# Attention 1 heads: finer interleaving of the row-maximum pieces with the score and value matmuls on the tensor engine, with the vector engine's reduction order changed to match

A Trainium2 kernel in raw Bass, reviewed for correctness before it was run.

## The reference

~~~python
import numpy as np
import jax
import jax.numpy as jnp
def _softmax(x, axis=-1):
    return jax.nn.softmax(x, axis=axis)
def _gelu(x):
    return jax.nn.gelu(x, approximate=True)
def _silu(x):
    return jax.nn.silu(x)
def _sigmoid(x):
    return jax.nn.sigmoid(x)
def _layernorm(x, axis=-1, eps=1e-05):
    m = jnp.mean(x, axis=axis, keepdims=True)
    v = jnp.var(x, axis=axis, keepdims=True)
    return (x - m) / jnp.sqrt(v + eps)
def _scatter_add(tgt, idx, src, axis=0):
    return tgt.at[idx].add(src)
def _segment_sum(src, seg, n):
    return jax.ops.segment_sum(src, seg, n)
kernel_name = 'mk_seq_preln_d2_jaxref_r8_88265c'
def setup_inputs(seed: int=0):
    np.random.seed(seed)
    _w = jnp.asarray
    def _L0_attn_setup():
        import jax, jax.numpy as jnp
        import numpy as np
        BATCH, SEQ, HIDDEN = (2, 512, 512)
        HEADS, HEAD_DIM, BLOCK = (32, 128, 32)
        LAYER_IDX, N_LAYERS = (1, 32)
        EPS = 1e-05
        def _decays():
            base = 1.0 / 2.0 ** (8.0 / HEADS)
            exponent = jnp.arange(HEADS, dtype=jnp.float32) + 1.0
            factor = 1.0 - LAYER_IDX / (N_LAYERS - 1 + 1e-05) + 1e-05
            slope = (base ** exponent * factor)[:, None, None]
            r = jnp.arange(BLOCK, dtype=jnp.float32) + 1.0
            q_decay = jnp.exp(-slope * r[:, None])
            k_decay = jnp.exp(-slope * (BLOCK - r)[:, None])
            diff = r[:, None] - r[None, :]
            diag = slope[None] * diff[None, None]
            diag = jnp.where(diag >= 0, -diag, -jnp.inf)
            diag_decay = jnp.exp(diag)
            block_decay = jnp.exp(-slope * BLOCK)
            return (q_decay, k_decay, diag_decay, block_decay)
        key = jax.random.key(seed)
        ks = jax.random.split(key, 5)
        s = 0.02
        return {'hidden_states': jax.random.normal(ks[0], (BATCH, SEQ, HIDDEN), jnp.float32), 'qkv_w': jax.random.normal(ks[1], (3 * HEADS * HEAD_DIM, HIDDEN), jnp.float32) * s, 'out_w': jax.random.normal(ks[2], (HIDDEN, HEADS * HEAD_DIM), jnp.float32) * s, 'gate_w': jax.random.normal(ks[3], (HEADS * HEAD_DIM, HIDDEN), jnp.float32) * s, 'norm_w': jnp.ones((HEADS * HEAD_DIM,), jnp.float32)}
    _L0_attn_in = _L0_attn_setup()
    def _L0_ffn_setup():
        import jax, jax.numpy as jnp
        import numpy as np
        DIM = 512
        HID = 1376
        R = 16
        SCALING = 32.0 / 16.0
        def _lora_linear(x, w, a, b):
            base = jnp.einsum('bsd,od->bso', x, w)
            low = jnp.einsum('bsr,or->bso', jnp.einsum('bsd,rd->bsr', x, a), b)
            return base + low * SCALING
        key = jax.random.key(seed)
        ks = jax.random.split(key, 10)
        s_in = 1.0 / np.sqrt(DIM)
        s_hid = 1.0 / np.sqrt(HID)
        return {'x': jax.random.normal(ks[0], (4, 256, DIM), jnp.float32), 'w1': jax.random.normal(ks[1], (HID, DIM), jnp.float32) * s_in, 'w3': jax.random.normal(ks[2], (HID, DIM), jnp.float32) * s_in, 'w2': jax.random.normal(ks[3], (DIM, HID), jnp.float32) * s_hid, 'lora_A1': jax.random.normal(ks[4], (R, DIM), jnp.float32) * s_in, 'lora_B1': jax.random.normal(ks[5], (HID, R), jnp.float32) * 0.02, 'lora_A3': jax.random.normal(ks[6], (R, DIM), jnp.float32) * s_in, 'lora_B3': jax.random.normal(ks[7], (HID, R), jnp.float32) * 0.02, 'lora_A2': jax.random.normal(ks[8], (R, HID), jnp.float32) * s_hid, 'lora_B2': jax.random.normal(ks[9], (DIM, R), jnp.float32) * 0.02}
    _L0_ffn_in = _L0_ffn_setup()
    def _L1_attn_setup():
        import jax, jax.numpy as jnp
        import numpy as np
        import math
        D_MODEL = 512
        N_HEADS = 32
        HEAD_DIM = D_MODEL // N_HEADS
        CLIP_QKV = 8.0
        ALIBI_BIAS_MAX = 8
        LN_EPS = 1e-05
        def _alibi_slopes(total_num_heads: int, alibi_bias_max: int) -> jnp.ndarray:
            next_p2 = 2 ** math.ceil(math.log2(total_num_heads))
            m = jnp.arange(1, next_p2 + 1, dtype=jnp.float32) * (alibi_bias_max / next_p2)
            slopes = 1.0 / jnp.power(2.0, m)
            if next_p2 != total_num_heads:
                slopes = jnp.concatenate([slopes[1::2], slopes[::2]])[:total_num_heads]
            return slopes
        def _layer_norm(x, w, b):
            mu = jnp.mean(x, axis=-1, keepdims=True)
            var = jnp.var(x, axis=-1, keepdims=True)
            return (x - mu) * jax.lax.rsqrt(var + LN_EPS) * w + b
        key = jax.random.key(seed)
        k0, k1, k2 = jax.random.split(key, 3)
        B, S = (2, 256)
        return {'hidden_states': jax.random.normal(k0, (B, S, D_MODEL), dtype=jnp.float32), 'w_qkv': jax.random.normal(k1, (3 * D_MODEL, D_MODEL), dtype=jnp.float32) * 0.02, 'q_ln_w': jnp.ones((D_MODEL,), jnp.float32), 'q_ln_b': jnp.zeros((D_MODEL,), jnp.float32), 'k_ln_w': jnp.ones((D_MODEL,), jnp.float32), 'k_ln_b': jnp.zeros((D_MODEL,), jnp.float32), 'w_out': jax.random.normal(k2, (D_MODEL, D_MODEL), dtype=jnp.float32) * 0.02}
    _L1_attn_in = _L1_attn_setup()
    def _L1_ffn_setup():
        import jax, jax.numpy as jnp
        import numpy as np
        B, S, D, F = (4, 256, 512, 2048)
        key = jax.random.key(seed)
        k = jax.random.split(key, 5)
        scale_in = 1.0 / np.sqrt(D)
        scale_out = 1.0 / np.sqrt(F)
        return {'input': jax.random.normal(k[0], (B, S, D), dtype=jnp.float32), 'inter_w': jax.random.normal(k[1], (D, F), dtype=jnp.float32) * scale_in, 'inter_b': jax.random.normal(k[2], (F,), dtype=jnp.float32) * 0.02, 'output_w': jax.random.normal(k[3], (F, D), dtype=jnp.float32) * scale_out, 'output_b': jax.random.normal(k[4], (D,), dtype=jnp.float32) * 0.02}
    _L1_ffn_in = _L1_ffn_setup()
    _d = {'L0_attn_hidden_states': _L0_attn_in['hidden_states'], 'L0_attn_qkv_w': _L0_attn_in['qkv_w'], 'L0_attn_out_w': _L0_attn_in['out_w'], 'L0_attn_gate_w': _L0_attn_in['gate_w'], 'L0_attn_norm_w': _L0_attn_in['norm_w'], 'L0_ffn_w1': _L0_ffn_in['w1'], 'L0_ffn_w3': _L0_ffn_in['w3'], 'L0_ffn_w2': _L0_ffn_in['w2'], 'L0_ffn_lora_A1': _L0_ffn_in['lora_A1'], 'L0_ffn_lora_B1': _L0_ffn_in['lora_B1'], 'L0_ffn_lora_A3': _L0_ffn_in['lora_A3'], 'L0_ffn_lora_B3': _L0_ffn_in['lora_B3'], 'L0_ffn_lora_A2': _L0_ffn_in['lora_A2'], 'L0_ffn_lora_B2': _L0_ffn_in['lora_B2'], 'L1_attn_w_qkv': _L1_attn_in['w_qkv'], 'L1_attn_q_ln_w': _L1_attn_in['q_ln_w'], 'L1_attn_q_ln_b': _L1_attn_in['q_ln_b'], 'L1_attn_k_ln_w': _L1_attn_in['k_ln_w'], 'L1_attn_k_ln_b': _L1_attn_in['k_ln_b'], 'L1_attn_w_out': _L1_attn_in['w_out'], 'L1_ffn_inter_w': _L1_ffn_in['inter_w'], 'L1_ffn_inter_b': _L1_ffn_in['inter_b'], 'L1_ffn_output_w': _L1_ffn_in['output_w'], 'L1_ffn_output_b': _L1_ffn_in['output_b']}
    _x0 = _d['L0_attn_hidden_states']
    _d['L0_attn_hidden_states'] = jax.random.normal(jax.random.fold_in(jax.random.key(seed), 1), (1, 1024, 512), dtype=_x0.dtype)
    del _x0
    return _d
def reference(L0_attn_hidden_states, L0_attn_qkv_w, L0_attn_out_w, L0_attn_gate_w, L0_attn_norm_w, L0_ffn_w1, L0_ffn_w3, L0_ffn_w2, L0_ffn_lora_A1, L0_ffn_lora_B1, L0_ffn_lora_A3, L0_ffn_lora_B3, L0_ffn_lora_A2, L0_ffn_lora_B2, L1_attn_w_qkv, L1_attn_q_ln_w, L1_attn_q_ln_b, L1_attn_k_ln_w, L1_attn_k_ln_b, L1_attn_w_out, L1_ffn_inter_w, L1_ffn_inter_b, L1_ffn_output_w, L1_ffn_output_b):
    def _L0_attn_ref(hidden_states, qkv_w, out_w, gate_w, norm_w):
        import jax, jax.numpy as jnp
        import numpy as np
        BATCH, SEQ, HIDDEN = (2, 512, 512)
        HEADS, HEAD_DIM, BLOCK = (32, 128, 32)
        LAYER_IDX, N_LAYERS = (1, 32)
        EPS = 1e-05
        def _decays():
            base = 1.0 / 2.0 ** (8.0 / HEADS)
            exponent = jnp.arange(HEADS, dtype=jnp.float32) + 1.0
            factor = 1.0 - LAYER_IDX / (N_LAYERS - 1 + 1e-05) + 1e-05
            slope = (base ** exponent * factor)[:, None, None]
            r = jnp.arange(BLOCK, dtype=jnp.float32) + 1.0
            q_decay = jnp.exp(-slope * r[:, None])
            k_decay = jnp.exp(-slope * (BLOCK - r)[:, None])
            diff = r[:, None] - r[None, :]
            diag = slope[None] * diff[None, None]
            diag = jnp.where(diag >= 0, -diag, -jnp.inf)
            diag_decay = jnp.exp(diag)
            block_decay = jnp.exp(-slope * BLOCK)
            return (q_decay, k_decay, diag_decay, block_decay)
        b, s, _ = hidden_states.shape
        h, d, bs = (HEADS, HEAD_DIM, BLOCK)
        nb = s // bs
        q_decay, k_decay, diag_decay, block_decay = _decays()
        qkv = jax.nn.silu(hidden_states @ qkv_w.T)
        qkv = qkv.reshape(b, s, h, 3, d)
        q = jnp.moveaxis(qkv[:, :, :, 0], 2, 1)
        k = jnp.moveaxis(qkv[:, :, :, 1], 2, 1)
        v = jnp.moveaxis(qkv[:, :, :, 2], 2, 1)
        def to_blocks(x):
            return jnp.moveaxis(x.reshape(b, h, nb, bs, d), 2, 0)
        qb, kb, vb = (to_blocks(q), to_blocks(k), to_blocks(v))
        def step(kv, blk):
            cq, ck, cv = blk
            scores = jnp.einsum('bhnd,bhmd->bhnm', cq, ck) * diag_decay
            intra = jnp.einsum('bhnm,bhmd->bhnd', scores, cv)
            inter = jnp.einsum('bhnd,bhde->bhne', cq * q_decay, kv)
            kv_next = kv * block_decay + jnp.einsum('bhnd,bhne->bhde', ck * k_decay, cv)
            return (kv_next, intra + inter)
        kv0 = jnp.zeros((b, h, d, d), hidden_states.dtype)
        _, out_blocks = jax.lax.scan(step, kv0, (qb, kb, vb))
        attn = jnp.moveaxis(out_blocks, 0, 2)
        attn = attn.reshape(b, h, s, d).transpose(0, 2, 1, 3).reshape(b, s, h * d)
        xf = attn.astype(jnp.float32)
        xf = xf * jax.lax.rsqrt(jnp.mean(xf * xf, axis=-1, keepdims=True) + EPS)
        normed = norm_w * xf.astype(attn.dtype)
        gate = jax.nn.sigmoid(hidden_states @ gate_w.T)
        return gate * normed @ out_w.T
    def _L0_ffn_ref(x, w1, w3, w2, lora_A1, lora_B1, lora_A3, lora_B3, lora_A2, lora_B2):
        import jax, jax.numpy as jnp
        import numpy as np
        DIM = 512
        HID = 1376
        R = 16
        SCALING = 32.0 / 16.0
        def _lora_linear(x, w, a, b):
            base = jnp.einsum('bsd,od->bso', x, w)
            low = jnp.einsum('bsr,or->bso', jnp.einsum('bsd,rd->bsr', x, a), b)
            return base + low * SCALING
        h1 = _lora_linear(x, w1, lora_A1, lora_B1)
        h3 = _lora_linear(x, w3, lora_A3, lora_B3)
        g = jax.nn.silu(h1) * h3
        return _lora_linear(g, w2, lora_A2, lora_B2)
    def _L1_attn_ref(hidden_states, w_qkv, q_ln_w, q_ln_b, k_ln_w, k_ln_b, w_out):
        import jax, jax.numpy as jnp
        import numpy as np
        import math
        D_MODEL = 512
        N_HEADS = 32
        HEAD_DIM = D_MODEL // N_HEADS
        CLIP_QKV = 8.0
        ALIBI_BIAS_MAX = 8
        LN_EPS = 1e-05
        def _alibi_slopes(total_num_heads: int, alibi_bias_max: int) -> jnp.ndarray:
            next_p2 = 2 ** math.ceil(math.log2(total_num_heads))
            m = jnp.arange(1, next_p2 + 1, dtype=jnp.float32) * (alibi_bias_max / next_p2)
            slopes = 1.0 / jnp.power(2.0, m)
            if next_p2 != total_num_heads:
                slopes = jnp.concatenate([slopes[1::2], slopes[::2]])[:total_num_heads]
            return slopes
        def _layer_norm(x, w, b):
            mu = jnp.mean(x, axis=-1, keepdims=True)
            var = jnp.var(x, axis=-1, keepdims=True)
            return (x - mu) * jax.lax.rsqrt(var + LN_EPS) * w + b
        B, S, D = hidden_states.shape
        qkv = jnp.einsum('bsd,ed->bse', hidden_states, w_qkv)
        qkv = jnp.clip(qkv, -CLIP_QKV, CLIP_QKV)
        q, k, v = jnp.split(qkv, 3, axis=-1)
        q = _layer_norm(q, q_ln_w, q_ln_b)
        k = _layer_norm(k, k_ln_w, k_ln_b)
        q = q.reshape(B, S, N_HEADS, HEAD_DIM)
        k = k.reshape(B, S, N_HEADS, HEAD_DIM)
        v = v.reshape(B, S, N_HEADS, HEAD_DIM)
        scale = HEAD_DIM ** (-0.5)
        scores = jnp.einsum('bqhd,bkhd->bhqk', q, k) * scale
        pos = jnp.arange(S)
        rel = pos[None, :] - pos[:, None]
        slopes = _alibi_slopes(N_HEADS, ALIBI_BIAS_MAX)
        bias = slopes[:, None, None] * rel.astype(jnp.float32)
        causal = rel <= 0
        scores = jnp.where(causal[None, None], scores + bias[None], -jnp.inf)
        probs = jax.nn.softmax(scores, axis=-1)
        attn = jnp.einsum('bhqk,bkhd->bqhd', probs, v).reshape(B, S, D)
        return jnp.einsum('bsd,ed->bse', attn, w_out)
    def _L1_ffn_ref(input, inter_w, inter_b, output_w, output_b):
        import jax, jax.numpy as jnp
        import numpy as np
        B, S, D, F = (4, 256, 512, 2048)
        h = jax.nn.gelu(jnp.einsum('bsd,df->bsf', input, inter_w) + inter_b, approximate=True)
        out = jnp.einsum('bsf,fd->bsd', h, output_w) + output_b
        return out
    x = L0_attn_hidden_states
    x = x + _L0_attn_ref(_layernorm(x, axis=-1), L0_attn_qkv_w, L0_attn_out_w, L0_attn_gate_w, L0_attn_norm_w)
    x = x + _L0_ffn_ref(_layernorm(x, axis=-1), L0_ffn_w1, L0_ffn_w3, L0_ffn_w2, L0_ffn_lora_A1, L0_ffn_lora_B1, L0_ffn_lora_A3, L0_ffn_lora_B3, L0_ffn_lora_A2, L0_ffn_lora_B2)
    x = x + _L1_attn_ref(_layernorm(x, axis=-1), L1_attn_w_qkv, L1_attn_q_ln_w, L1_attn_q_ln_b, L1_attn_k_ln_w, L1_attn_k_ln_b, L1_attn_w_out)
    x = x + _L1_ffn_ref(_layernorm(x, axis=-1), L1_ffn_inter_w, L1_ffn_inter_b, L1_ffn_output_w, L1_ffn_output_b)
    return x
_drawn_inputs = setup_inputs
def setup_inputs(seed=0):
    import zlib
    import numpy as np
    out = dict(_drawn_inputs(seed))
    spreads = {'L0_attn_norm_w': (1.0, 0.2),
     'L1_attn_q_ln_w': (1.0, 0.6),
     'L1_attn_q_ln_b': (0.0, 0.8),
     'L1_attn_k_ln_w': (1.0, 0.6),
     'L1_attn_k_ln_b': (0.0, 0.8)}
    factors = {'L1_ffn_inter_b': 6.651, 'L1_ffn_output_b': 4.647}
    for name, (base, spread) in spreads.items():
        noise = np.random.default_rng([zlib.crc32(name.encode()), seed]).standard_normal(out[name].shape)
        drawn = base * np.exp(spread * noise) if base else spread * noise
        out[name] = jnp.asarray(drawn.astype(out[name].dtype))
    for name, factor in factors.items():
        out[name] = (out[name] * factor).astype(out[name].dtype)
    return out
~~~

## The kernel before

This version passed the check below.

Parts that the change does not touch are left out, as marked.

~~~python
import concourse.bass as bass
from concourse import mybir
from contextlib import ExitStack
F32 = mybir.dt.float32
F32R = mybir.dt.float32r
BF16 = mybir.dt.bfloat16
ALU = mybir.AluOpType
ACT = mybir.ActivationFunctionType
AX = mybir.AxisListType
P = 128
T = 1024
NT = T // P
D = 512
KT = D // P
BANK = 512
EPS = 1e-5
H0, DH0 = 32, 128
G4 = 4
NG = H0 // G4
NC = T // P
CST = 2 * P + 2
W4 = 4 * 512
F0 = 1376
NF0 = -(-F0 // P)
LR = 96
LORA_SCALE = 2.0
H1, DH1 = 32, 16
CLIP = 8.0
# ... lines 29 to 35 left out
class Sems:
# ... lines 37 to 39 left out
    def __call__(self, name):
        if name not in self._known:
            self._known[name] = self._nc.alloc_semaphore(name=f"{self._stage}_{name}")
# ... lines 43 to 46 left out
def ln_vector(nc, dve, s, b, x_ready=None):
    ahead = 3
    def stats(t):
        if x_ready is not None:
# ... lines 51 to 53 left out
        nc.vector.bn_aggr(b["meanvar"][:, t, :], b["stats"][:, t, :]).then_inc(s("ln_meanvar"), 1)
    for t in range(ahead):
        stats(t)
    for t in range(NT):
        if t + ahead < NT:
            stats(t + ahead)
        dve.wait_ge(s("ln_hi"), t + 1)
        nc.vector.tensor_tensor(b["xh_l"][:, :, t * P:(t + 1) * P],
# ... lines 62 to 98 left out
def stage_attention0(nc, top, x_dram, wqkgv, wout, cst_dram, normw_dram):
    ctx = ExitStack()
    with ctx:
        def sb(name, shape, dt=F32):
            return ctx.enter_context(nc.sbuf_tensor(f"a0_{name}", shape, dt))
        s = Sems(nc, ctx, "a0")
        ps = ctx.enter_context(nc.psum_tensor("a0_ps", [P, 8, BANK], F32))
        flat = ps[:, :, :].rearrange("p b c -> p (b c)")
        UNIT = [flat[:, 0:1024], flat[:, 1024:2048]]
        TU = flat[:, 2048:3072]
        SC = flat[:, 3072:4096]
# ... lines 110 to 129 left out
        x_again = v_nat
        early = [v_nat[:, 4 * i:4 * i + 4, :].rearrange("p a b -> p (a b)") for i in range(2)]
        b = dict(top, ps=ps, xh_h=xh_h, xh_l=xh_l, xn=gt[:, :].rearrange("p (a b) -> p a b", a=2))
        ident = top["ident"]
        heads_of = lambda ap: ap.rearrange("p (c q) -> p c q", c=NC)
        block = ctx.enter_context(nc.Block())
        PROJ = [0, 7, 10, 13]
        Q_UNIT, K_UNIT, G_UNIT = [0, 1, 0, 1], [1, 0, 1, 0], [0, 1, 0, 1]
        @block.sync
        def _(sp):
# ... lines 140 to 143 left out
            def load_weights(g, j, split=None):
                sp.wait_ge(s("w_ready"), g * G4 + j if split is None else split)
                sp.dma_start(raw[:, 0:W4], wqkgv[g, j]).then_inc(s("raw_in"), 16)
            def load_out(g, j):
# ... lines 148 to 150 left out
            for j in (1, 2):
                sp.dma_start(early[j - 1], wqkgv[0, j]).then_inc(s(f"early_in{j}"), 16)
            load_weights(0, 3, 1)
            for j in range(2):
# ... lines 155 to 173 left out
        def _(pool):
# ... lines 175 to 192 left out
            def split_first(part):
# ... lines 194 to 198 left out
                last = nc.gpsimd.tensor_tensor(w_l[:, 0, w], raw[:, w], w_h[:, 0, w], ALU.subtract)
                last.then_inc(s("first_split" if part < 3 else "w_ready"), 1)
            for t in range(NT):
                ln_gpsimd(nc, pool, s, b, t)
# ... lines 203 to 207 left out
            def step(g, j, more):
                pool.wait_ge(s("proj_done"), 16 * g + [7, 10, 13, 16][j])
                if more:
                    split_weights(g + 1, j)
                pool.wait_ge(s("out_done"), 8 * g + (4 if j >= 2 else 0))
                split_out(g, j)
            for j in range(G4):
# ... lines 215 to 224 left out
        def _(act):
# ... lines 226 to 230 left out
            def step(g, j, first):
# ... lines 232 to 242 left out
                if j == 0:
                    for i in range(4):
                        act.wait_ge(s("proj_done"), done + 3 + i)
                        nc.scalar.activation(v_nat[:, 2 * i:2 * i + 2, :].rearrange("p a b -> p (a b)"),
                                             UNIT[i % 2], ACT.Silu).then_inc(s("v_ready"), 1)
                act.wait_ge(s("proj_done"), done + (7 if j == 0 else 3))
                if not first:
                    act.wait_ge(s("gated"), n)
# ... lines 251 to 258 left out
        def _(dve):
# ... lines 260 to 263 left out
            for j in (1, 2):
                dve.wait_ge(s(f"early_in{j}"), 16)
                nc.vector.tensor_copy(w_h[:, j, :], early[j - 1]).then_inc(s("early_hi"), 1)
                dve.wait_ge(s("early_hi"), j)
                nc.vector.tensor_tensor(w_l[:, j, :], early[j - 1], w_h[:, j, :], ALU.subtract
                                        ).then_inc(s("w_ready"), 1)
            dve.wait_ge(s("nw_in"), 16)
# ... lines 271 to 274 left out
            def states(n, jp):
                dve.wait_ge(s("updates_done"), n)
                nc.vector.tensor_copy(state[:, 0, :], TU[:, 0:P]).then_inc(s("state_step"), 1)
                for c in range(1, NC - 1):
                    dve.wait_ge(s("state_step"), (NC - 2) * (n - 1) + c)
                    nc.vector.scalar_tensor_tensor(
                        out=state[:, c, :], in0=state[:, c - 1, :], scalar=cst[:, jp % 2, CST - 1:CST],
                        in1=TU[:, c * P:(c + 1) * P], op0=ALU.mult, op1=ALU.add
                    ).then_inc(s("state_step" if c < NC - 2 else "state_done"), 1)
            def gate(n, jp, pairs):
                nwcol = nw_half[:, n - 1:n] if isinstance(n, int) else nw_half[:, bass.ds(n - 1, 1)]
                dve.wait_ge(s("gate_ready"), n)
                dve.wait_ge(s("squared"), n)
# ... lines 288 to 305 left out
            def step(g, j, first):
# ... lines 307 to 313 left out
                nc.vector.tensor_tensor(heads_of(qdT[:, :]), heads_of(qT[:, :]),
                                        cst[:, j % 2:j % 2 + 1, P:2 * P].to_broadcast([P, NC, P]), ALU.mult
                                        ).then_inc(s("q_decayed"), 1)
                if j == 2 or (j == 0 and not first):
                    add_out(2 * g - (j == 0))
                dve.wait_ge(s("keys_turned"), n + 1)
# ... lines 320 to 345 left out
        def _(pe):
# ... lines 347 to 417 left out
            def step(g, j, first, group0):
# ... lines 419 to 422 left out
                if not first:
                    if j in (0, 2):
                        pe.wait_ge(s("k_ready"), n)
                    elif j == 1 and group0:
                        pe.wait_ge(s("v_ready"), 4)
                    else:
                        pe.wait_ge(s("out_added"), 8 * g + (-1 if j == 1 else 3))
                project(Q_UNIT[j], j, 0, first)
                if not first:
                    update(n, jp)
                    if j in (0, 2) or (j == 1 and group0):
                        pe.wait_ge(s("gate_ready"), n)
                    else:
                        pe.wait_ge(s("out_added"), 8 * g + (0 if j == 1 else 4))
                else:
                    pe.wait_ge(s("first_split"), 2)
                project(K_UNIT[j], j, 512)
                if not first:
                    attend(n, jp)
                if j == 0:
# ... lines 443 to 451 left out
                    pe.wait_ge(s("v_ready"), n + 3)
                else:
                    pe.wait_ge(s("q_ready"), n + 1)
                project(G_UNIT[j], j, 1024)
                if j == 0 and not first:
                    output_pair(2 * g - 1, n, "v_ready", n + 4)
                if j == 2:
# ... lines 459 to 474 left out
def stage_ffn0(nc, top, w1_dram, w3_dram, w2_dram, lora_a_dram, lora_b2_dram):
    ctx = ExitStack()
    with ctx:
        def sb(name, shape, dt=F32):
            return ctx.enter_context(nc.sbuf_tensor(f"f0_{name}", shape, dt))
        s = Sems(nc, ctx, "f0")
        ps = ctx.enter_context(nc.psum_tensor("f0_ps", [P, 8, BANK], F32))
        H1, H3, DELTA, OUT = ps[:, 0, :], ps[:, 1, :], ps[:, 2, :], 4
        xh_h, xh_l = sb("xh_h", [P, KT, T], F32R), sb("xh_l", [P, KT, T], F32R)
        WC = 512 + P
# ... lines 485 to 500 left out
        LO = slice(32, 64)
        LO_S = slice(64, 96)
        flat = lambda ap: ap.rearrange("p a b -> p (a b)")
        w_dram = {1: w1_dram, 3: w3_dram, 2: w2_dram}
        FREED = {1: "w1_split", 3: "w3_split", 2: "w2_merged"}
# ... lines 506 to 628 left out
        def _(pe):
# ... lines 630 to 670 left out
            for half in range(2):
                n0 = half * NF0
                step(n0, half, False if half else None, True)
                if half:
                    pe.wait_ge(s("out_added"), 4)
# ... lines 676 to 679 left out
def stage_attention1(nc, top, a):
    ctx = ExitStack()
    with ctx:
        def sb(name, shape, dt=F32):
            return ctx.enter_context(nc.sbuf_tensor(f"a1_{name}", shape, dt))
# ... lines 685 to 691 left out
def attention1_qkv(nc, top, q2, k2, v1, w_dram, ln_dram):
    ctx = ExitStack()
    with ctx:
        def sb(name, shape, dt=F32):
            return ctx.enter_context(nc.sbuf_tensor(f"a1q_{name}", shape, dt))
        s = Sems(nc, ctx, "a1q")
        ps = ctx.enter_context(nc.psum_tensor("a1q_ps", [P, 8, BANK], F32))
# ... lines 699 to 702 left out
        R = 4
        FIRST = 3
# ... lines 705 to 709 left out
        QK = 2 * NT
# ... lines 711 to 773 left out
        def _(dve):
# ... lines 775 to 785 left out
            for m in range(3 * NT):
                r = m % R
                dve.wait_ge(s("proj_done"), m + 1)
                if m < QK:
# ... lines 790 to 796 left out
                    nc.vector.bn_aggr(mv[:, r, :], st[:, r, :]).then_inc(s("stats"), 1)
                else:
                    nc.vector.tensor_scalar(v1[:, m % NT, :, 0:DH1], by_head(ps[:, m % 8, :]), CLIP, -CLIP,
                                            ALU.min, ALU.max).then_inc(s("clipped"), 1)
# ... lines 801 to 808 left out
        def _(pe):
# ... lines 810 to 824 left out
            for m in range(FIRST, 3 * NT):
                if m < NT:
                    ln_tensor(nc, pe, s, b, range(m + 1, min(m + 2, NT)))
                    pe.wait_ge(s("ln_lo"), m + 1)
                else:
                    pe.wait_ge(s("w_split"), KT * (m // NT + 1))
                    pe.wait_ge(s("clipped"), m - 7)
                for k in range(KT):
                    part(m, k)
QROW = 4 * DH1
MAXROW = QROW + 2 * NT
ROWS = 96
BIG = 1e30
def attention1_heads(nc, top, q2, k2, v1, attn, a):
    ctx = ExitStack()
    with ctx:
        def sb(name, shape, dt=F32):
            return ctx.enter_context(nc.sbuf_tensor(f"a1h_{name}", shape, dt))
        s = Sems(nc, ctx, "a1h")
        ps = ctx.enter_context(nc.psum_tensor("a1h_ps", [P, 8, BANK], F32))
        two = lambda i: ps[:, i:i + 2, :].rearrange("p a b -> p (a b)")
        S = [two(0), two(2)]
        M = [ps[:, 4, :], ps[:, 5, :]]
        R = [ps[:, 0, :], ps[:, 2, :]]
        O = two(6)
# ... lines 850 to 852 left out
        QT = [sb(f"QT{i}", [ROWS, T], F32R) for i in range(4)]
# ... lines 854 to 866 left out
        AUG = slice(QROW, ROWS)
        GROUPS = H1 // 4
        PIECES = [(t, 0, (t + 1) * P) for t in range(4)]
        for t in range(4, NT):
            PIECES += [(t, 0, BANK), (t, 1, (t - 3) * P)]
        NP = len(PIECES)
        mbank = lambda k: M[1 - k % 2]
        def at(i, w):
            return slice(i * w, (i + 1) * w) if isinstance(i, int) else bass.ds(i * w, w)
        def gather_pair(engine, p):
            src = q2[:, :, at(p, 64)].rearrange("p t (a d) -> p t a d", d=DH1)
# ... lines 878 to 885 left out
            sp.dma_start(slope[AUG, :], a["a1_slope"]).then_inc(s("const_in"), 16)
            sp.dma_start(maskf[:, :, :], a["a1_mask"]).then_inc(s("const_in"), 16)
            def max_row(i, e):
                sp.wait_ge(s("crow_ready"), i + 1)
                sp.dma_start(QT[e][MAXROW:MAXROW + 1, :].bitcast(F32).rearrange("o (t q) -> o t q", t=NT),
                             crow[:, e % 2, :].bitcast(F32)).then_inc(s(f"max_in{e % 2}"), 16)
            with sp.Fori(0, GROUPS) as g:
                for e in range(4):
                    max_row(4 * g + e, e)
        @block.gpsimd
        def _(pool):
            pool.wait_ge(s("const_in"), 48)
            def gather(p, pp, first, second):
                if not first:
                    pool.wait_ge(s("turned"), 2 * p)
                if not first:
                    gather_pair(nc.gpsimd, p)
                if not (first or second):
                    pool.wait_ge(s("scored"), 8 * (2 * p - 2))
                for h in range(2):
                    if not first:
                        pool.wait_ge(s("gathered"), 4 * p + 4)
                    nc.gpsimd.tensor_tensor(QT[2 * pp + h][AUG, :], aug[AUG, 1, :],
                                            slope[AUG, at(2 * p + h, 1)].to_broadcast([ROWS - QROW, T]), ALU.mult
                                            ).then_inc(s("qaug"), 1)
                    pool.wait_ge(s("qaug"), 2 * p + h + 1)
                if not (first or second):
                    pool.wait_ge(s("values_done"), 2 * p - 2)
                nc.gpsimd.tensor_copy(vs[:, pp, :, :],
                                      v1[:, :, :, :].rearrange("p t h d -> p t (h d)")[:, :, at(p, 2 * V1)]
                                      ).then_inc(s("v_gathered"), 1)
            gather(0, 0, True, False)
            gather(1, 1, False, True)
            with pool.Fori(1, GROUPS) as g:
                for pp in range(2):
                    gather(2 * g + pp, pp, False, False)
        @block.scalar
        def _(act):
            act.wait_ge(s("const_in"), 48)
            nc.scalar.copy(KTs[0][AUG, :], aug[AUG, 0, :]).then_inc(s("act_const"), 1)
            nc.scalar.copy(mask[:, :, :], maskf[:, :, :]).then_inc(s("act_const"), 1)
            nc.scalar.copy(identb[:, :], ident[:, :]).then_inc(s("act_const"), 1)
            def stacks(pairs, e):
                act.wait_ge(s("turned"), 2 * pairs + 1)
                nc.scalar.copy(QT[e][0:QROW, :], S[0][0:QROW, :]).then_inc(s("stacks_first"), 1)
                act.wait_ge(s("turned"), 2 * pairs + 2)
                nc.scalar.copy(KTs[e][0:QROW, :], S[1][0:QROW, :]).then_inc(s("stacks_first"), 1)
            def exp(i, e, kt):
                act.wait_ge(s("scored"), 8 * i + kt + 1)
                if kt == 0 and not (isinstance(i, int) and i < 2):
                    act.wait_ge(s("values_done"), i - 1)
                nc.scalar.activation(pr[e % 2][kt][:, :], S[kt % 2][:, kt * P:T], ACT.Exp, scale=0.25
                                     ).then_inc(s("exp_done"), 1)
            def take_output(i):
                act.wait_ge(s("values_done"), i)
                if not (isinstance(i, int) and i < 2):
                    act.wait_ge(s("rows_done"), 2 * i - 2)
                nc.scalar.copy(osb[:, :], O).then_inc(s("o_taken"), 1)
            def step(i, e, pair=None, first=False):
                if pair is not None:
                    stacks(pair, (e + 2) % 4)
                for kt in range(NT):
                    exp(i, e, kt)
                    if kt == 3 and not first:
                        take_output(i)
            nc.scalar.copy(KTs[1][AUG, :], aug[AUG, 0, :]).then_inc(s("act_const"), 1)
            stacks(0, 0)
            for e in (2, 3):
                nc.scalar.copy(KTs[e][AUG, :], aug[AUG, 0, :]).then_inc(s("act_const"), 1)
            for e in range(4):
                step(e, e, 1 + e // 2 if e % 2 == 0 else None, e == 0)
            with act.Fori(1, GROUPS - 1) as g:
                for e in range(4):
                    step(4 * g + e, e, 2 * g + 1 + e // 2 if e % 2 == 0 else None)
            for e in range(4):
                step(H1 - 4 + e, e, H1 // 2 - 1 if e == 0 else None)
            take_output(H1)
        @block.vector
        def _(dve):
            gather_pair(nc.vector, 0)
            nc.vector.memset(O, 0.0).then_inc(s("o_clear"), 1)
            nc.vector.memset(mx2[:, :, :], BIG).then_inc(s("mx2_clear"), 1)
            dve.wait_ge(s("mx2_clear"), 1)
            def stacks(pairs, e):
                dve.wait_ge(s("turned"), 2 * pairs + 1)
                nc.vector.tensor_copy(QT[e + 1][0:QROW, :], S[0][QROW:2 * QROW, :]).then_inc(s("stacks_second"), 1)
                dve.wait_ge(s("turned"), 2 * pairs + 2)
                nc.vector.tensor_copy(KTs[e + 1][0:QROW, :], S[1][QROW:2 * QROW, :]).then_inc(s("stacks_second"), 1)
            def maxima(h, k0, k1):
                for k in range(k0, k1):
                    t, c, n = PIECES[k]
                    dve.wait_ge(s("piece_done"), NP * h + k + 1)
                    nc.vector.tensor_reduce(mx2[:, t, c:c + 1], mbank(k)[:, 0:n], AX.X, ALU.max, negate=True
                                            ).then_inc(s("reduced"), 1)
            def maximum(h, e):
                dve.wait_ge(s("reduced"), NP * h + NP)
                nc.vector.tensor_tensor(mx[:, e % 2, :], mx2[:, :, 0], mx2[:, :, 1], ALU.min
                                        ).then_inc(s("max_ready"), 1)
            def sum_rows(i, half):
                dve.wait_ge(s("rows_done"), 2 * i - 1 + half)
                if half == 0 and not (isinstance(i, int) and i < 2):
                    dve.wait_ge(s("rows_scaled"), i - 1)
                nc.vector.tensor_reduce(orow[:, 4 * half:4 * half + 4, :],
                                        R[half].rearrange("p (t c d) -> p t d c", t=4, c=4)[:, :, 0:V1, :],
                                        AX.X, ALU.add).then_inc(s("rows_summed"), 1)
            def scale_rows(i):
                dve.wait_ge(s("rows_summed"), 2 * i)
                nc.vector.reciprocal(rsum[:, :, :], orow[:, :, DH1:V1]).then_inc(s("rsum_ready"), 1)
                dve.wait_ge(s("rsum_ready"), i)
                cols = slice((i - 1) * DH1, i * DH1) if isinstance(i, int) else bass.ds((i - 1) * DH1, DH1)
                nc.vector.tensor_tensor(attn[:, :, cols], orow[:, :, 0:DH1], rsum[:, :, :].to_broadcast([P, NT, DH1]),
                                        ALU.mult).then_inc(s("rows_scaled"), 1)
            def step(i, e, pair=None, first=False, ahead=2, g=None):
                if pair is not None:
                    stacks(pair, (e + 2) % 4)
                if ahead >= 1:
                    take_max_row(i + 1, e + 1, g)
                if ahead == 2:
                    maxima(i + 2, 0, 10)
                if not first:
                    sum_rows(i, 0)
                if ahead == 2:
                    maxima(i + 2, 10, 11)
                if not first:
                    sum_rows(i, 1)
                if ahead == 2:
                    maxima(i + 2, 11, NP)
                    maximum(i + 2, e)
                if not first:
                    scale_rows(i)
            def take_max_row(i, e1, g):
                dve.wait_ge(s("max_turned"), i + 1)
                if g is not None:
                    dve.wait_ge(s(f"max_in{e1 % 2}"), 32 * g + 16 * (e1 // 2))
                elif i >= 2:
                    dve.wait_ge(s(f"max_in{i % 2}"), 16 * (i // 2))
                nc.vector.tensor_copy(crow[:, e1 % 2, :], M[0][0:NT, 0:P]).then_inc(s("crow_ready"), 1)
            stacks(0, 0)
            maxima(0, 0, NP)
            maximum(0, 0)
            take_max_row(0, 0, None)
            maxima(1, 0, NP)
            maximum(1, 1)
            for e in range(4):
                step(e, e, 1 + e // 2 if e % 2 == 0 else None, e == 0)
            with dve.Fori(1, GROUPS - 1) as g:
                for e in range(4):
                    step(4 * g + e, e, 2 * g + 1 + e // 2 if e % 2 == 0 else None, g=g)
            for e in range(4):
                step(H1 - 4 + e, e, H1 // 2 - 1 if e == 0 else None, ahead=min(2, 3 - e))
            for half in range(2):
                sum_rows(H1, half)
            scale_rows(H1)
            dve.wait_ge(s("rows_scaled"), H1)
        @block.tensor
        def _(pe):
            pe.wait_ge(s("o_clear"), 1)
            pe.wait_ge(s("act_const"), 3)
            def turn(p, i):
                pe.wait_ge(s("gathered"), 4 * p + 4)
                for src, out, exps in ((qs, S[0], -1), (ks, S[1], 0)):
                    if i is not None:
                        pe.wait_ge(s("exp_done"), 8 * i + exps)
                    for t in range(NT):
                        last = nc.tensor.transpose(out[:, t * P:(t + 1) * P],
                                                   src[:, t, :, :, :].rearrange("p a b d -> p (a b d)"), ident[:, :])
                    last.then_inc(s("turned"), 1)
            def piece(h, e, k):
                t, c, n = PIECES[k]
                out = mbank(k)
                if k == 1:
                    pe.wait_ge(s("crow_ready"), h)
                elif k >= 2:
                    pe.wait_ge(s("reduced"), NP * h + k - 1)
                diagonal = t // 4 == c
                n = max(n, 2 * P)
                last = nc.tensor.matmul(out[:, 0:n], QT[e][:, t * P:(t + 1) * P],
                                        KTs[e][:, c * BANK:c * BANK + n], start=True, stop=not diagonal)
                if diagonal:
                    d = t * P - c * BANK
                    last = nc.tensor.matmul(out[:, d:d + P], identb[:, :], mask[:, 0, :], start=False, stop=True)
                last.then_inc(s("piece_done"), 1)
            def stacks_ready(pair):
                pe.wait_ge(s("stacks_first"), 2 * pair + 2)
                pe.wait_ge(s("stacks_second"), 2 * pair + 2)
            def aug_ready(h):
                pe.wait_ge(s("qaug"), h + 1)
                if isinstance(h, int) and 1 <= h < 4:
                    pe.wait_ge(s("act_const"), min(h + 3, 6))
            def turn_max(h, e):
                pe.wait_ge(s("max_ready"), h + 1)
                nc.tensor.transpose(M[0][0:NT, 0:P], mx[:, e % 2, :], ident[:, :]).then_inc(s("max_turned"), 1)
            def score(i, e, kt, drained):
                for count in drained:
                    pe.wait_ge(*count)
                if kt >= 2:
                    pe.wait_ge(s("exp_done"), 8 * i + kt - 1)
                out = S[kt % 2]
                spans = [(kt * P, BANK), (BANK, T)] if kt < 4 else [(kt * P, T)]
                for n, (q0, q1) in enumerate(spans):
                    w0 = min(q0, q1 - 2 * P)
                    last = nc.tensor.matmul(out[:, w0:q1], KTs[e][:, kt * P:(kt + 1) * P], QT[e][:, w0:q1],
                                            start=True, stop=n == 1)
                    if n == 0:
                        last = nc.tensor.matmul(out[:, q0:q0 + P], identb[:, :], mask[:, 1, :], start=False, stop=True)
                last.then_inc(s("scored"), 1)
            def values(i, e, g, part):
                b, vb = (e - 1) % 2, (e - 1) % 4
                if part == 0:
                    pe.wait_ge(s("exp_done"), 8 * i)
                    pe.wait_ge(s("v_gathered"), 2 * g + (e + 1) // 2)
                    if not (isinstance(i, int) and i < 2):
                        pe.wait_ge(s("o_taken"), i - 1)
                c = min(part, 1)
                for kt in range(4, NT) if part == 2 else range(4):
                    cls = slice(32 * (kt % 4), 32 * (kt % 4) + V1)
                    q0, q1 = max(c * BANK, kt * P), (c + 1) * BANK
                    last = nc.tensor.matmul(O[cls, q0:q1], vs[:, vb // 2, kt, (vb % 2) * V1:(vb % 2 + 1) * V1],
                                            pr[b][kt][:, q0 - kt * P:q1 - kt * P], start=kt < 4,
                                            stop=part == 0 or part == 2, tile_position=(0, 32 * (kt % 4)))
                if part == 2:
                    last.then_inc(s("values_done"), 1)
            def output_rows(i, half):
                if half == 0:
                    pe.wait_ge(s("o_taken"), i)
                for t in range(4):
                    q = (4 * half + t) * P
                    last = nc.tensor.transpose(R[half][:, t * P:(t + 1) * P], osb[:, q:q + P], ident[:, :])
                last.then_inc(s("rows_done"), 1)
            def step(i, e, g, first=False, ahead=2, turning=True):
                e2, pair = (e + 2) % 4, 2 * g + e // 2
                if not (isinstance(i, int) and i < 2):
                    pe.wait_ge(s("rows_summed"), 2 * i - 2)
                if e % 2 == 0 and turning:
                    turn(pair + 1, None if first else i)
                    if not first:
                        values(i, e, g, 0)
                    drained = [[(s(f"stacks_{n}"), 2 * pair + 3 + kt) for n in ("first", "second")] for kt in range(2)]
                else:
                    drained = [[(s("exp_done"), 8 * i - 1 + kt)] for kt in range(2)]
                pe.wait_ge(s(f"max_in{e % 2}"), 32 * g + 16 * (e // 2 + 1))
                turned = e % 2 == 0 and turning
                order = ([(), (0, 1), (2, 3), (4, 5), (6, 7), (8, 9), (10,), (11,)] if turned else
                         [(0,), (1, 2), (3, 4), (5, 6), (7, 8), (9,), (10,), (11,)])
                for kt in range(NT):
                    score(i, e, kt, drained[kt] if kt < 2 else ())
                    if turned <= kt < 3 and not first:
                        values(i, e, g, kt)
                    if kt == 0 and ahead >= 1:
                        turn_max(i + 1, (e + 1) % 4)
                    if kt == turned and ahead == 2:
                        aug_ready(i + 2)
                    if kt in (5, 6) and not first:
                        output_rows(i, kt - 5)
                    if ahead == 2:
                        for k in order[kt]:
                            piece(i + 2, e2, k)
            turn(0, None)
            stacks_ready(0)
            aug_ready(0)
            for k in range(NP):
                piece(0, 0, k)
            turn_max(0, 0)
            aug_ready(1)
            for k in range(NP):
                piece(1, 1, k)
            for e in range(4):
                step(e, e, 0, first=e == 0)
            with pe.Fori(1, GROUPS - 1) as g:
                for e in range(4):
                    step(4 * g + e, e, g)
            for e in range(4):
                i = H1 - 4 + e
                step(i, e, GROUPS - 1, ahead=min(2, 3 - e), turning=e == 0)
            for part in range(3):
                values(H1, 0, GROUPS, part)
            pe.wait_ge(s("rows_summed"), 2 * H1 - 2)
            output_rows(H1, 0)
            output_rows(H1, 1)
def attention1_out(nc, top, attn, w_dram):
    ctx = ExitStack()
    with ctx:
        def sb(name, shape, dt=F32):
            return ctx.enter_context(nc.sbuf_tensor(f"a1o_{name}", shape, dt))
        s = Sems(nc, ctx, "a1o")
        ps = ctx.enter_context(nc.psum_tensor("a1o_ps", [P, 8, BANK], F32))
        t_h, t_l = sb("t_h", [P, KT, T], F32R), sb("t_l", [P, KT, T], F32R)
        raw = sb("raw", [P, KT * D])
        w_h, w_l = sb("w_h", [P, KT * D], F32R), sb("w_l", [P, KT * D], F32R)
        x = top["x"]
        block = ctx.enter_context(nc.Block())
        bank = lambda t: ps[:, t, :].rearrange("p (k q) -> p k q", k=KT)
        @block.sync
        def _(sp):
            for k in range(KT):
                w = slice(k * D, (k + 1) * D)
                sp.dma_start(raw[:, w], w_dram[:, w]).then_inc(s(f"raw_in{k}"), 16)
        @block.gpsimd
        def _(pool):
            for k in range(KT):
                w = slice(k * D, (k + 1) * D)
                pool.wait_ge(s(f"raw_in{k}"), 16)
                split_hi(nc.gpsimd, w_h[:, w], raw[:, w]).then_inc(s("w_hi"), 1)
                pool.wait_ge(s("w_hi"), k + 1)
                nc.gpsimd.tensor_tensor(w_l[:, w], raw[:, w], w_h[:, w], ALU.subtract).then_inc(s("w_split"), 1)
        @block.scalar
        def _(act):
            for t in range(NT):
                act.wait_ge(s("turned"), t + 1)
                nc.scalar.copy(t_h[:, :, t * P:(t + 1) * P], bank(t)).then_inc(s("hi"), 1)
        @block.vector
        def _(dve):
            for t in range(NT):
                dve.wait_ge(s("hi"), t + 1)
                nc.vector.tensor_tensor(t_l[:, :, t * P:(t + 1) * P], bank(t), t_h[:, :, t * P:(t + 1) * P],
                                        ALU.subtract).then_inc(s("lo"), 1)
            for t in range(NT):
                dve.wait_ge(s("out_done"), t + 1)
                nc.vector.tensor_tensor(x[:, t, :], x[:, t, :], ps[:, t, :], ALU.add).then_inc(s("added"), 1)
            dve.wait_ge(s("added"), NT)
        @block.tensor
        def _(pe):
            for t in range(NT):
                for k in range(KT):
                    last = nc.tensor.transpose(ps[:, t, k * P:(k + 1) * P], attn[:, t, k * P:(k + 1) * P],
                                               top["ident"][:, :])
                last.then_inc(s("turned"), 1)
            def part(t, k):
                q, w = slice(t * P, (t + 1) * P), slice(k * D, (k + 1) * D)
                return mm3(nc, ps[:, t, :], t_h[:, k, q], t_l[:, k, q], w_h[:, w], w_l[:, w], k == 0, k == KT - 1)
            for k in range(2):
                pe.wait_ge(s("w_split"), k + 1)
                for t in range(NT):
                    if k == 0:
                        pe.wait_ge(s("lo"), t + 1)
                    part(t, k)
            pe.wait_ge(s("w_split"), KT)
            for t in range(NT):
                part(t, 2)
                part(t, 3).then_inc(s("out_done"), 1)
def stage_ffn1(nc, top, w1_dram, w2_dram, b1_dram, b2_dram, out_dram):
    ctx = ExitStack()
    with ctx:
        def sb(name, shape, dt=F32):
            return ctx.enter_context(nc.sbuf_tensor(f"f1_{name}", shape, dt))
        s = Sems(nc, ctx, "f1")
        ps = ctx.enter_context(nc.psum_tensor("f1_ps", [P, 8, BANK], F32))
        OUT = 4
        xh_h, xh_l = sb("xh_h", [P, KT, T], F32R), sb("xh_l", [P, KT, T], F32R)
        raw = {w: sb(f"raw{w}", [P, 2, 512]) for w in (1, 2)}
        w_h = {w: sb(f"w{w}_h", [P, 2, 512], F32R) for w in (1, 2)}
        w_l = {w: sb(f"w{w}_l", [P, 2, 512], F32R) for w in (1, 2)}
        b1 = sb("b1", [P, NF1])
        b2 = sb("b2", [P, D])
        h = sb("h", [P, 2, BANK])
        h_h, h_l = sb("h_h", [P, 2, BANK], F32R), sb("h_l", [P, 2, BANK], F32R)
        x = top["x"]
        b = dict(top, ps=ps, xh_h=xh_h, xh_l=xh_l, xn=sb("xn", [P, 2, D]))
        block = ctx.enter_context(nc.Block())
        w_dram = {1: w1_dram, 2: w2_dram}
        PAIRS = NF1 // 2
        @block.sync
        def _(sp):
            sp.dma_start(b1[:, :], b1_dram).then_inc(s("b_in"), 16)
            sp.dma_start(b2[:, :], b2_dram.to_broadcast([P, D])).then_inc(s("b_in"), 16)
            for half in range(2):
                for w in (1, 2):
                    for i in range(2):
                        if half:
                            sp.wait_ge(s(f"w{w}_split"), NF1 - 1 + i)
                        sp.dma_start(raw[w][:, i, :], w_dram[w][i]).then_inc(s(f"raw{w}_in{i}"), 16)
                with sp.Fori(1, PAIRS) as f2:
# ... lines 1258 to 1293 left out
        def _(act):
            ln_scalar(nc, act, s, b)
            act.wait_ge(s("b_in"), 32)
            def gelu(n, i, bias):
                act.wait_ge(s("h_done"), n + 1)
                if not (isinstance(n, int) and n < 2):
                    act.wait_ge(s("h_split"), n - 1)
                nc.scalar.activation(h[:, i, :], ps[:, i, :], ACT.Gelu_apprx_tanh, bias=bias
# ... lines 1302 to 1309 left out
        def _(dve):
            ln_vector(nc, dve, s, b)
            def split(n, i):
                dve.wait_ge(s("h_ready"), n + 1)
                if not (isinstance(n, int) and n < 2):
                    dve.wait_ge(s("out_step"), n - 1)
                nc.vector.tensor_copy(h_h[:, i, :], h[:, i, :]).then_inc(s("h_hi"), 1)
# ... lines 1317 to 1331 left out
        def _(pe):
            ln_tensor(nc, pe, s, b, range(4))
            pe.wait_ge(s("ln_lo"), 4)
            def hidden(n, half, i):
                pe.wait_ge(s("w1_split"), n + 1)
                if not (isinstance(n, int) and n < 2):
                    pe.wait_ge(s("h_ready"), n - 1)
                q = slice(half * BANK, (half + 1) * BANK)
# ... lines 1340 to 1352 left out
            for half in range(2):
# ... lines 1354 to 1358 left out
                if half:
                    pe.wait_ge(s("out_added"), 4)
                else:
                    ln_tensor(nc, pe, s, b, range(4, NT))
                    pe.wait_ge(s("ln_lo"), NT)
# ... lines 1364 to 1369 left out
def program(nc, a, out):
    ctx = ExitStack()
    with ctx:
        def sb(name, shape, dt=F32):
            return ctx.enter_context(nc.sbuf_tensor(name, shape, dt))
# ... lines 1375 to 1454 left out
def kernel(**inputs):
# ... lines 1456 to 1460 left out
    for name, value in arrange(inputs).items():
        arrays["in_" + name] = np.ascontiguousarray(value)
        args[name] = nc.dram_tensor("in_" + name, value.shape, F32, kind="ExternalInput").ap()
    out = nc.dram_tensor("out_0", (T, D), F32, kind="ExternalOutput").ap()
# ... lines 1465 to 1468 left out
~~~

## The change

The twelve row-maximum pieces of head i+2 are spread more evenly over the eight score steps of head i, some before and some after the value and transpose work. This gives the tensor engine independent work while it waits for the exponentials, and lets some reductions start sooner. In odd steps the first piece goes out ahead of the transpose of head i+1's maxima. The vector engine therefore reduces that piece before it copies the maximum row. Even steps keep the first piece behind the transpose.

~~~diff
--- before.py
+++ after.py
@@ -997,12 +997,15 @@
                                         ALU.mult).then_inc(s("rows_scaled"), 1)
             def step(i, e, pair=None, first=False, ahead=2, g=None):
                 if pair is not None:
                     stacks(pair, (e + 2) % 4)
+                early = 1 if e % 2 and ahead == 2 else 0
+                if early:
+                    maxima(i + 2, 0, early)
                 if ahead >= 1:
                     take_max_row(i + 1, e + 1, g)
                 if ahead == 2:
-                    maxima(i + 2, 0, 10)
+                    maxima(i + 2, early, 10)
                 if not first:
                     sum_rows(i, 0)
                 if ahead == 2:
                     maxima(i + 2, 10, 11)
@@ -1124,23 +1127,27 @@
                 else:
                     drained = [[(s("exp_done"), 8 * i - 1 + kt)] for kt in range(2)]
                 pe.wait_ge(s(f"max_in{e % 2}"), 32 * g + 16 * (e // 2 + 1))
                 turned = e % 2 == 0 and turning
-                order = ([(), (0, 1), (2, 3), (4, 5), (6, 7), (8, 9), (10,), (11,)] if turned else
-                         [(0,), (1, 2), (3, 4), (5, 6), (7, 8), (9,), (10,), (11,)])
+                order = ([(0, 0, 0), (0, 1, 2), (2, 3, 4), (4, 5, 6), (6, 7, 8), (8, 9, 10), (10, 11, 11), (11, 12, 12)]
+                         if turned else
+                         [(0, 1, 1), (1, 2, 3), (3, 4, 5), (5, 6, 7), (7, 8, 8), (8, 9, 9), (9, 10, 10), (10, 11, 12)])
+                def pieces(k0, k1):
+                    if ahead == 2:
+                        for k in range(k0, k1):
+                            piece(i + 2, e2, k)
                 for kt in range(NT):
                     score(i, e, kt, drained[kt] if kt < 2 else ())
+                    if kt == turned and ahead == 2:
+                        aug_ready(i + 2)
+                    pieces(*order[kt][0:2])
                     if turned <= kt < 3 and not first:
                         values(i, e, g, kt)
                     if kt == 0 and ahead >= 1:
                         turn_max(i + 1, (e + 1) % 4)
-                    if kt == turned and ahead == 2:
-                        aug_ready(i + 2)
                     if kt in (5, 6) and not first:
                         output_rows(i, kt - 5)
-                    if ahead == 2:
-                        for k in order[kt]:
-                            piece(i + 2, e2, k)
+                    pieces(*order[kt][1:3])
             turn(0, None)
             stacks_ready(0)
             aug_ready(0)
             for k in range(NP):
~~~

## The check

The check is the build for the chip, then a run in the instruction-level simulator with its race detector on. The run must end, and the outputs must be finite and agree with the reference within bounds. The ways it can end:

A. it passes
B. a data race: two accesses to the same memory (SBUF, PSUM or DRAM) that nothing orders, a PSUM bank conflict among them
C. a semaphore race: a wait that different increments can meet, or an increment or clear that is not ordered with a wait and can change what the wait sees
D. deadlock or hang: instructions wait on each other for ever, whether the build finds the cycle, the simulator stops, or the run times out
E. NaN or inf turns up in an output or on the way
F. wrong values: finite, but they differ from the reference by more than the check allows
G. a read of memory that was never written or still holds another tile's data, or an access out of bounds
H. the build refuses the kernel: no space, an operand or instruction that the hardware rules do not allow, or a check of the builder such as low-precision accumulation
I. the chip stops the program with an error

## The review, before the run

**Schedule coverage.** Each `order` row is now `(k0, k1, k2)`, issuing `pieces(k0, k1)` then `pieces(k1, k2)`. Both tables run 0 to 12 without gap or repeat. `piece_done` still rises by 12 per head, in the order in which `maxima` waits. The odd-step condition `early = 1 if e % 2 and ahead == 2` matches the tensor engine. In the last group, e=2 has `ahead` 1 and issues no piece.

**Deadlock.**
- In odd steps PE issues piece 0, `turn_max`, then piece 1, which waits for `crow_ready >= h`. DVE reduces piece 0, then runs `take_max_row`, so the orders agree.
- In even steps piece 10 comes before `output_rows(i, 1)` and needs only nine reductions. DVE makes ten before `sum_rows(i, 0)`, whose transposes are issued at kt=5.
- Piece 11 needs ten reductions, which precede any wait on the second half of the rows.
- `aug_ready` now precedes some `values` parts. The pool needs `values_done` of at most i-2 (even i) or i-3 (odd i) by then, and it is i-1. No cycle found.

**Operands of piece 0.** QT and KTs rows come from `stacks`, waited for in the preceding even step through `drained`. The AUG rows are covered by `aug_ready`, still ahead of the piece.

**M[0] (bank 4).** It holds odd pieces and the turned maxima. `turn_max` waits for `max_ready`, which follows all twelve reductions. Piece 1 waits for `crow_ready`. Safe.

**M[1] (bank 5).** This deserves the least trust. It holds the even pieces, so piece 0 of head h overwrites piece 10 of head h-1. `piece` has no wait for k=0. Before the change the protection was positional: `turn_max(i + 1, ...)` came first and waited for `max_ready >= i + 2`, hence every reduction of head i+1. In odd steps piece 0 now precedes it.

What remains is the step's opening wait, `pe.wait_ge(s("rows_summed"), 2 * i - 2)`. For i=3 that is 4, reached by `sum_rows(2, 1)`, which DVE issues after the reduction of head 4's piece 10. With in-order DVE completion this orders bank 5 in steady state.

That wait is guarded by `if not (isinstance(i, int) and i < 2)`, so it is absent for i=1. Step 0 runs no `sum_rows` either, so the count could not help. Working i=1:
- The last reduction wait in step 0 is at piece(2, 11): `reduced >= 24 + 10 = 34`. The reduction of piece(2, 10) is the 35th.
- Step 1 waits for `max_in1 >= 16`. That follows `crow_ready >= 2`, set by `take_max_row(1)`, which DVE issues before any reduction of head 2.
- `score(1, 1, 0)` waits for `exp_done >= 7`. ACT's step 0 waits only for `turned` and `scored`, never for these reductions.
- `aug_ready(3)` waits for `qaug >= 4` and `act_const >= 6`, from the pool and ACT. Neither depends on the 35th reduction.
- `piece(3, 3, 0)` then writes M[1] columns 0:256, while DVE's `tensor_reduce` of piece(2, 10) reads M[1] columns 0:512.

Nothing orders this PE write after that DVE read. The Trainium skill's PSUM page says that a TensorE write and a VectorE read in one bank and quadrant collide if they overlap. The exponential and the score matmul may give the reduction time to finish, but no semaphore enforces it.

**mx2.** The early reduction rewrites `mx2[:, 0, 0]` after `maximum` read it. Previously `max_turned` stood between them. Now only DVE program order does: a weaker, secondary point.

**Numerics and layout.** Matmul shapes, start flags, masks and scaling are unchanged. No new allocation or uninitialised read.

The repair is to make piece 0 wait for `reduced >= NP * h - 1`.

Chances: A 0.13, B 0.80, C 0.02, D 0.02, E 0.005, F 0.015, G 0.005, H 0.005, I 0.00.

Forecast: B

## The result

The version failed with a data race.

~~~text
PsumBankConflict: PSUM bank conflict (core 0): PE WRITE(a1h_ps) and the earlier DVE READ(a1h_ps) both use PSUM bank 5, partitions 0-31, and nothing orders them: the earlier instruction is DVE instruction #839 and engine PE is only synchronized with DVE instructions through #838. Two engines may not access one 2048-byte PSUM bank within the same 32-partition quadrant at the same time, reads included and whether or not their bytes overlap (here partitions 0-127 on DVE and 0-127 on PE): the bank is one single-ported RAM per partition and the hardware does not arbitrate. On trn2 the NEFF runs to completion and NRT reports TRAINIUM_NC_ERROR_TYPE_PSUM_COLLISION (NRT_EXEC_COMPLETED_WITH_ERR, code 1004), a colliding read can return corrupted data and a colliding Activation or DVE write is mostly dropped; measured for every pairing of a PE write, an Activation read or write and a DVE read or write in one block, clean across quadrants and across banks. Order the two with a semaphore wait, or put them on different banks. (neuron-cc's scheduler fences such pairs, in a pass concourse does not run; Tile serializes the accesses to each PSUM bank.)
Prior Instruction I-5125 : DVE TensorReduce wait:S[a1h_piece_done]>=35 out=[dt.float32@a1h_mx2_set+14:[[16, 128], [1, 1]]] in=[dt.float32@a1h_ps_set+2560:[[4096, 128], [1, 512]]] op=AluOpType.max axis=AxisListType.X negate=True  update:S[a1h_reduced]++1
Current Instruction I-5887 :  PE Matmult wait:S[a1h_act_const]>=6 out=[dt.float32@a1h_ps_set+2560:[[4096, 128], [1, 256]]] in=[dt.float32r@a1h_KT3_set:[[1024, 96], [1, 256]], dt.float32r@a1h_QT3_set:[[1024, 96], [1, 128]]] start_tensor_calc=True stop_tensor_calc=False tile_size=(128, 128) tile_position=(0, 0) 
~~~

## The repair

A later version passed the same check. Against the failing version:

~~~diff
--- before.py
+++ after.py
@@ -966,18 +966,20 @@
             nc.vector.memset(O, 0.0).then_inc(s("o_clear"), 1)
             nc.vector.memset(mx2[:, :, :], BIG).then_inc(s("mx2_clear"), 1)
             dve.wait_ge(s("mx2_clear"), 1)
             def stacks(pairs, e):
                 dve.wait_ge(s("turned"), 2 * pairs + 1)
                 nc.vector.tensor_copy(QT[e + 1][0:QROW, :], S[0][QROW:2 * QROW, :]).then_inc(s("stacks_second"), 1)
                 dve.wait_ge(s("turned"), 2 * pairs + 2)
                 nc.vector.tensor_copy(KTs[e + 1][0:QROW, :], S[1][QROW:2 * QROW, :]).then_inc(s("stacks_second"), 1)
             def maxima(h, k0, k1):
+                if k0 == 0 and not (isinstance(h, int) and h == 0):
+                    dve.wait_ge(s("max_ready"), h)
                 for k in range(k0, k1):
                     t, c, n = PIECES[k]
                     dve.wait_ge(s("piece_done"), NP * h + k + 1)
                     nc.vector.tensor_reduce(mx2[:, t, c:c + 1], mbank(k)[:, 0:n], AX.X, ALU.max, negate=True
                                             ).then_inc(s("reduced"), 1)
             def maximum(h, e):
                 dve.wait_ge(s("reduced"), NP * h + NP)
                 nc.vector.tensor_tensor(mx[:, e % 2, :], mx2[:, :, 0], mx2[:, :, 1], ALU.min
                                         ).then_inc(s("max_ready"), 1)
@@ -1050,19 +1052,21 @@
                     if i is not None:
                         pe.wait_ge(s("exp_done"), 8 * i + exps)
                     for t in range(NT):
                         last = nc.tensor.transpose(out[:, t * P:(t + 1) * P],
                                                    src[:, t, :, :, :].rearrange("p a b d -> p (a b d)"), ident[:, :])
                     last.then_inc(s("turned"), 1)
             def piece(h, e, k):
                 t, c, n = PIECES[k]
                 out = mbank(k)
-                if k == 1:
+                if k == 0 and not (isinstance(h, int) and h == 0):
+                    pe.wait_ge(s("reduced"), NP * h - 1)
+                elif k == 1:
                     pe.wait_ge(s("crow_ready"), h)
                 elif k >= 2:
                     pe.wait_ge(s("reduced"), NP * h + k - 1)
                 diagonal = t // 4 == c
                 n = max(n, 2 * P)
                 last = nc.tensor.matmul(out[:, 0:n], QT[e][:, t * P:(t + 1) * P],
                                         KTs[e][:, c * BANK:c * BANK + n], start=True, stop=not diagonal)
                 if diagonal:
                     d = t * P - c * BANK
~~~

## Which parts matter

Each of these was run through the same check:

- only the part of the repair at lines 975 to 975 (from `for k in range(k0, k1):`) of the failing version: failed with a data race, as before
- only the part of the repair at lines 1059 to 1059 (from `if k == 1:`) of the failing version: failed with a data race ("RaceCondition: Single-core race (core 0) / WRITE(a1h_mx2) without proper synchronization with prior op READ(a1h_mx2) which is DVE instruction #841, but this WRITE is only synchronized with DVE instructions through #840. / Prior Instruction I-5129 : DVE TensorTensor wait:S[a1h_reduced]>=36 out=[dt.float32@a1h_mx_set:[[16, 128], [1, 8]]] in=[dt.float32@a1h_mx2_set:[[16, 128], [2, 8]], dt.float32@a1h_mx2_set+1:[[16, 128], [2, 8]]] op=AluOpType.min  update:S[a1h_max_ready]++1")

## Why

**The fault.** Pieces alternate between two PSUM banks through `mbank = lambda k: M[1 - k % 2]`. Even pieces use M[1], which is bank 5. Piece 0 of head h therefore overwrites what piece 10 of head h-1 left there. In `piece`, k=1 and k>=2 have waits, but k=0 has none.

Before the change, the order of issue protected piece 0. In an odd step `turn_max(i + 1, ...)` came first. It waited for `max_ready >= i + 2`, which `maximum` raises only after all twelve reductions of head i+1. The change moves `pieces(*order[kt][0:2])` ahead of `turn_max`, and the odd table starts with `(0, 1, 1)`.

**Step i=1.** PE's last reduction wait before this point is `piece(2, 11)`: `reduced >= 24 + 11 - 1 = 34`. The 34th reduction is that of piece 9. The 35th, of piece 10, reads bank 5.

In later steps `pe.wait_ge(s("rows_summed"), 2 * i - 2)` closes the gap: DVE reaches that count in `sum_rows(i - 1, 1)`, after the reduction of piece 10 of head i+1. The wait is skipped for i < 2, and step 0 runs no `sum_rows`.

**The message.** The earlier read waits for `piece_done>=35`, reads `ps+2560` (bank 5) over 512 columns and writes `mx2+14`. Offset 14 is t=7, c=0, so this is piece 10 of head 2, DVE #839. PE knows DVE only through #838, the 34th reduction. The write uses QT3 and KT3 and follows `act_const>=6`, the wait of `aug_ready(3)`. It is piece 0 of head 3.

**A second fault.** DVE's early reduction of piece(3, 0) writes `mx2[:, 0, 0]`, which `maximum(2)` (#841, `reduced>=36`) reads. Previously `take_max_row` stood between them, with its wait on `max_turned`. Now `maxima(i + 2, 0, early)` comes first. DVE has waited only for its own #840.

By the code, later odd steps are covered by `scale_rows`, whose `rsum_ready` wait follows `maximum`. Step 0 has `first=True` and skips it. The restriction of both faults to i=1 is read from the code; each message printed shows one failure.

**The repair.** Both parts are needed.
- In `piece`, `pe.wait_ge(s("reduced"), NP * h - 1)` waits for 35 when h=3, exactly the reduction of piece 10. It removes the bank conflict. Alone, it fails on `mx2`.
- In `maxima`, `dve.wait_ge(s("max_ready"), h)` waits for 3, the increment made by `maximum(2)`. It removes the `mx2` race. Alone, it leaves the failure as it was.

Both waits name the completion of the last reader, so they cure the orderings rather than hide them. They also apply in even steps, where older waits already imply them. Turning `if k == 1` into `elif` is syntax only. The schedule tables stay as changed.

**Not settled.** No run shows whether the accesses overlapped in time, only that nothing ordered them.

## On a chip

The bank conflict could do harm: the Trainium skill's PSUM page reports that an overlapping TensorE write and VectorE read of one bank and quadrant raise a collision error (status 1004) and mostly return wrong data to the reader, but whether the two overlap in time here is not shown. For the `mx2` overwrite, the data hazard that the VectorE page measures between consecutive instructions is a read after a write, so nothing shown says whether a write after a read does harm.

## The review in hindsight

The forecast and the cause were right, down to the trip. The deciding step was working i=1 with numbers: `reduced >= 24 + 10 = 34`, the 35th reduction still open, and the `rows_summed` wait absent under `i < 2`. The message confirms the bank, the head and the piece.

One real flaw remains. The review saw the `mx2` overwrite and wrote: "Now only DVE program order does: a weaker, secondary point." It then gave as the whole repair "make piece 0 wait for `reduced >= NP * h - 1`". That wait alone still fails, with a data race on `mx2`.

What was left unchecked is whether program order on one engine is enough. The kernel itself takes more care: `dve.wait_ge(s("reduced"), NP * h + NP)` and the `rsum_ready` wait in `scale_rows` order DVE reads after DVE's own writes, and the `rows_scaled` wait in `sum_rows` orders a DVE write of `orow` after DVE's own reads of it. Asking which DVE wait in step 0 or step 1 covers `max_ready` would have given none before the early reduction, since `first=True` skips `scale_rows`.

## What to carry to other kernels

When work is moved ahead of an instruction that waits, list every reuse that the wait was ordering, PSUM banks and SBUF buffers alike, and make sure that each is still covered by a wait or an explicit drain. Check the first trips by number: guards such as `i < 2` or `first` can drop the waits that cover the steady state. Two instructions on VectorE need the same care: here the check refused a VectorE write after a VectorE read until a semaphore wait stood between them. Between two engines, guard PSUM by bank and 32-partition quadrant, since the overlap of bytes is not what decides.
